# A change to a kernel

A Trainium2 kernel in raw Bass. Each change is traced through the code before it is run; then its result is given, and at the end why.

## The inputs

From the reference program:

~~~python
kernel_name = 'mk_sandwich_d1_jaxref_r8_30a805'
_drawn_inputs = setup_inputs
def setup_inputs(seed: int=0):
    np.random.seed(seed)
    _w = jnp.asarray
    def _L0_attn_setup():
        import jax, jax.numpy as jnp
        import numpy as np
        import math
        D_MODEL = 256
        N_HEADS = 16
        D_HEAD = D_MODEL // N_HEADS
        key = jax.random.key(seed)
        ks = jax.random.split(key, 6)
        B, S, D = (4, 256, D_MODEL)
        scale = 1.0 / math.sqrt(D)
        x = jax.random.normal(ks[0], (B, S, D), dtype=jnp.float32)
        Wq = jax.random.normal(ks[1], (D, D), dtype=jnp.float32) * scale
        Wk = jax.random.normal(ks[2], (D, D), dtype=jnp.float32) * scale
        Wv = jax.random.normal(ks[3], (D, D), dtype=jnp.float32) * scale
        Wo = jax.random.normal(ks[4], (D, D), dtype=jnp.float32) * scale
        bo = jax.random.normal(ks[5], (D,), dtype=jnp.float32) * 0.01
        return {'x': x, 'Wq': Wq, 'Wk': Wk, 'Wv': Wv, 'Wo': Wo, 'bo': bo}
    _L0_attn_in = _L0_attn_setup()
    def _L0_ffn_setup():
        import jax, jax.numpy as jnp
        import numpy as np
        B, S, D, H = (4, 256, 256, 1024)
        def fwht(x):
            orig_shape = x.shape
            n = orig_shape[-1]
            x = x.reshape(-1, n)
            h = 1
            while h < n:
                xb = x.reshape(-1, n // (2 * h), 2, h)
                a = xb[:, :, 0, :]
                b = xb[:, :, 1, :]
                x = jnp.stack([a + b, a - b], axis=2).reshape(-1, n)
                h *= 2
            scale = jnp.asarray(1.0 / np.sqrt(n), dtype=x.dtype)
            return (x * scale).reshape(orig_shape)
        key = jax.random.key(seed)
        kx, k1, k2, k3 = jax.random.split(key, 4)
        x = jax.random.normal(kx, (B, S, D), dtype=jnp.float32)
        W1 = jax.random.normal(k1, (H, D), dtype=jnp.float32) * (1.0 / np.sqrt(D))
        W2 = jax.random.normal(k2, (D, H), dtype=jnp.float32) * (1.0 / np.sqrt(H))
        W3 = jax.random.normal(k3, (H, D), dtype=jnp.float32) * (1.0 / np.sqrt(D))
        return {'x': x, 'W1': W1, 'W2': W2, 'W3': W3}
    _L0_ffn_in = _L0_ffn_setup()
    _d = {'L0_attn_x': _L0_attn_in['x'], 'L0_attn_Wq': _L0_attn_in['Wq'], 'L0_attn_Wk': _L0_attn_in['Wk'], 'L0_attn_Wv': _L0_attn_in['Wv'], 'L0_attn_Wo': _L0_attn_in['Wo'], 'L0_attn_bo': _L0_attn_in['bo'], 'L0_ffn_W1': _L0_ffn_in['W1'], 'L0_ffn_W2': _L0_ffn_in['W2'], 'L0_ffn_W3': _L0_ffn_in['W3']}
    _x0 = _d['L0_attn_x']
    _d['L0_attn_x'] = jax.random.normal(jax.random.fold_in(jax.random.key(seed), 1), (4, 1024, 256), dtype=_x0.dtype)
    del _x0
    return _d
def setup_inputs(seed=0):
    import zlib
    import numpy as np
    out = dict(_drawn_inputs(seed))
    spreads = {}
    factors = {}
    for name, (base, spread) in spreads.items():
        noise = np.random.default_rng([zlib.crc32(name.encode()), seed]).standard_normal(out[name].shape)
        drawn = base * np.exp(spread * noise) if base else spread * noise
        out[name] = jnp.asarray(drawn.astype(out[name].dtype))
    for name, factor in factors.items():
        out[name] = (out[name] * factor).astype(out[name].dtype)
    return out
~~~

## The kernel

This version passes the check below. Parts that the changes do not touch are left out, as marked.

~~~python
from contextlib import ExitStack
import concourse.bass as bass
from concourse import mybir
F32 = mybir.dt.float32
F32R = mybir.dt.float32r
BF16 = mybir.dt.bfloat16
ALU = mybir.AluOpType
ACT = mybir.ActivationFunctionType
AX = mybir.AxisListType
P = 128
B, S, D, H = 4, 1024, 256, 1024
HEADS, DH = 16, 16
HG = 4
KC = D // P
QT = 256
NQ = B * S // QT
NT = B * HEADS // HG
NF = H // P
EPS = 1e-5
SCALE = 0.25
NEG = -1e30
CH = 512
LEAD = 16
MB = 3
STEPS = [(c, kb) for c in range(S // CH) for kb in range(4 * c + 4)]
PIECES = [(p, i, r) for c in range(2) for r in range(c + 1) for p in range(2) for i in range(4 * c, 4 * c + 4)]
NS, NM = len(STEPS), len(PIECES)
M_AT = [0, 3, 3, 2, 2, 2, 2, 2, 3, 2, 2, 1]
M_FROM = [sum(M_AT[:s]) for s in range(NS)]
class Plan:
    def __init__(self, uses, halves, places, lo_before, lo_after):
        self.uses = uses
        self.halves = halves
        self.read = {halves.get(u, at): u for at, u in uses.items()}
        self.hi = {u[1]: 2 * at[0] + at[1] + 2 for at, u in uses.items() if u[0] == "ffn"}
        self.lo_before, self.lo_after = lo_before, lo_after
        self.places = places
FULL = Plan(
    {(0, 0): ("ffn", 0), (0, 1): ("ffn", 1), (1, 0): ("maxT", 1), (1, 1): ("ffn", 2), (2, 0): ("ffn", 3),
     (2, 1): ("lnT", 0), (3, 0): ("ffn", 4), (3, 1): ("qk", 0), (4, 0): ("ffn", 5), (4, 1): ("qk", 1),
     (5, 0): ("attn", 0), (5, 1): ("maxT", 0), (6, 0): ("ffn", 6), (7, 0): ("ffn", 7),
     (8, 0): ("down", 0), (10, 0): ("ln2T", 0), (11, 0): ("v", 0)},
    {("down", 0): (9, 1), ("v", 0): (11, 1)},
    {"reciprocals": (2, 0), "normalise_o": (3, 1), "oc_hi": (4, 0), "oc_lo": (4, 1), "stats_an": (5, 1), "rstd_an": 6, "shift_an": (6, 1),
     "an": (7, 0), "x1": 7, "stats_x1": (8, 0), "rstd_x1": 8, "xn2": (9, 0)},
    {1: (0,), 5: (4,), 6: (5,), 7: (6,), 8: (7,)}, {1: (1,), 2: (2,), 3: (3,)})
LATE = Plan(
    {(0, 0): ("ffn", 0), (0, 1): ("ffn", 1), (1, 0): ("maxT", 1), (1, 1): ("ffn", 2), (2, 1): ("ffn", 3),
     (3, 1): ("ffn", 4), (4, 1): ("ffn", 5), (5, 0): ("attn", 0), (5, 1): ("maxT", 0), (6, 0): ("ffn", 6),
     (7, 0): ("ffn", 7), (8, 0): ("down", 0), (10, 0): ("ln2T", 0)},
    {("down", 0): (9, 1)}, FULL.places, FULL.lo_before, FULL.lo_after)
EARLY = Plan(
    {(1, 0): ("maxT", 1), (2, 1): ("lnT", 0), (3, 1): ("qk", 0), (4, 0): ("qk", 1), (4, 1): ("v", 0),
     (5, 1): ("maxT", 0)}, {}, {}, {}, {})
TAIL = Plan(
    {(0, 0): ("ffn", 0), (0, 1): ("ffn", 1), (1, 0): ("ffn", 2), (1, 1): ("ffn", 3), (2, 0): ("ffn", 4),
     (2, 1): ("attn", 0), (3, 0): ("ffn", 5), (3, 1): ("ffn", 6), (4, 0): ("ffn", 7), (8, 0): ("down", 0),
# ... lines 58 to 62 left out
FRONT_USES = [("lnT", 0), ("v", 0), ("qk", 0), ("qk", 1)]
def plan_of(second, maxima, front, wo_stage):
    if not (second or maxima):
        return TAIL
    return EARLY if not wo_stage else FULL if front else LATE
def uses_of(second, maxima, front, wo_stage, ffn_stage):
    has = {("maxT", 1): second, ("maxT", 0): maxima, "lnT": front, "qk": front, "v": front, "attn": wo_stage, "ln2T": wo_stage,
           "ffn": ffn_stage, "down": ffn_stage}
    uses = plan_of(second, maxima, front, wo_stage or ffn_stage).uses
    order = [uses[k] for k in sorted(uses)]
    return {u: n for n, u in enumerate(u for u in order if has.get(u, has.get(u[0])))}
def ring(maxima):
    return 2 if maxima else 2 + MB
def diagonal(s):
    c, kb = STEPS[s]
    return kb >= 4 * c
def span(s):
    c, kb = STEPS[s]
    q0 = max(CH * c, P * kb)
    return q0, CH * (c + 1) - q0
def piece(k):
    p, i, r = PIECES[k]
    k0 = 512 * r
    w = min(512, P * (i + 1) - k0)
    return p, i, r, k0, w, k0 + w == P * (i + 1)
# ... lines 88 to 100 left out
def block(nc, x, wqT, wkT, wvT, woT, bo, w1T, w3T, w2T, had, ident, upper, out):
    ctx = ExitStack()
    with ctx:
        def sb(name, shape, dt=F32):
            return ctx.enter_context(nc.sbuf_tensor(name, shape, dt))
        def sem(name):
            return ctx.enter_context(nc.semaphore(name))
        qk_dram = nc.dram_tensor("qk_scratch", [B, 4, 3, P, S], F32).ap()
        o_dram = nc.dram_tensor("o_scratch", [B, 2, HEADS, 32, CH], F32).ap()
        r_dram = nc.dram_tensor("r_scratch", [NQ, HEADS, QT], F32).ap()
# ... lines 111 to 116 left out
        wqk = [sb(f"wqk_{n}", [P, KC, 2 * D], F32R) for n in ("hi", "lo")]
        wv = [sb(f"wv_{n}", [P, KC, D], F32R) for n in ("hi", "lo")]
        wo = [sb(f"wo_{n}", [P, KC, D], F32R) for n in ("hi", "lo")]
        bo_r = [sb(f"bo_{n}", [1, D], F32R) for n in ("hi", "lo")]
        ones = sb("ones", [1, P], F32R)
        w13 = [sb(f"w13_{n}", [P, 2, KC, H], F32R) for n in ("hi", "lo")]
        w2 = [sb(f"w2_{n}", [P, NF, D], F32R) for n in ("hi", "lo")]
        xa = sb("xa", [P, 2, D])
        xn = sb("xn", [P, 2, D])
        xT = [sb(f"xT_{n}", [P, KC, QT], F32R) for n in ("hi", "lo")]
        qk = [sb(f"qk_{n}", [P, 4, QT], F32R) for n in ("hi", "lo")]
# ... lines 128 to 130 left out
        Vg = [sb(f"Vg{i}", [P, S // P, HG, 32]) for i in range(2)]
        Pt = sb("Pt", [P, 2, HG, CH])
# ... lines 133 to 140 left out
        oT = [sb(f"oT_{n}", [P, KC, QT], F32R) for n in ("hi", "lo")]
# ... lines 142 to 145 left out
        nT = [sb(f"nT_{n}", [P, KC, QT], F32R) for n in ("hi", "lo")]
        hh = [sb(f"hh_{n}", [P, NF, QT], F32R) for n in ("hi", "lo")]
# ... lines 148 to 155 left out
        hadF, upF, bo_row = On[:, 0, 0:P], On[:, 0, P:2 * P], On[0:1, 1, 0:D]
# ... lines 157 to 161 left out
        raw_w13 = flat.rearrange("p (m k n) -> p m k n", m=2, k=KC)
        def w13_part(half, t):
            return w13[half][:].rearrange("p m k n -> p (m k n)")[:, bass.ds(1024 * t, 1024)]
        Sp = ctx.enter_context(nc.psum_tensor("Sp", [P, 2, 512], F32))
        Vp = ctx.enter_context(nc.psum_tensor("Vp", [P, 512], F32))
        XMp = ctx.enter_context(nc.psum_tensor("XMp", [P, 2 + MB, 512], F32))
        Xp, Mp = XMp, XMp[:, 2:2 + MB, :]
        def X2(bank):
            return Xp[:, bank, :].rearrange("p (j d) -> p j d", j=2)
# ... lines 171 to 174 left out
        small_set = sem("small_set")
        spare_set = sem("spare_set")
        bf_set = sem("bf_set")
        hi_set = sem("hi_set")
# ... lines 179 to 193 left out
        stacked = [{part: [sem(f"stacked{n}_{part}{p}") for p in range(2)] for part in ("Q0", "K0", "Q1", "K1")}
                   for n in range(2)]
        vg_set = sem("vg_set")
# ... lines 197 to 199 left out
        s_full, exp_done = sem("s_full"), sem("exp_done")
        p_masked = sem("p_masked")
        pv_done = sem("pv_done")
        o_copy = sem("o_copy")
# ... lines 204 to 214 left out
        def after(s, n):
            return n + LEAD if any(s is l for l in led) else n
# ... lines 217 to 221 left out
            def load_xa(a):
                sp.wait_ge(a_xn, after(a_xn, a))
                sp.dma_start(xa[:], x_rows[a % NQ]).then_inc(xa_in, 16)
            def store_qk(a):
                sp.wait_ge(a_qkhi, after(a_qkhi, 2 * a + 2))
                sp.wait_ge(a_qklo, after(a_qklo, 2 * a + 2))
                cols = bass.ds((a % 4) * QT, QT)
                for half, m0_, m1_, slot in ((0, 0, 4, 0), (1, 0, 2, 1), (0, 0, 2, 2), (0, 2, 4, 1), (1, 2, 4, 2)):
                    sp.dma_start(qk_dram[a // 4, m0_:m1_, slot, :, cols].rearrange("m p t -> p m t"),
                                 qk[half][:, m0_:m1_, :].bitcast(F32)).then_inc(qk_out, 16)
# ... lines 232 to 247 left out
            def maxima_rows(t, par, c):
                sp.wait_ge(m_row, after(m_row, 2 * t + c + 1))
                for h in range(HG):
                    row = 64 * (h % 2) + 48
                    sp.dma_start(Qs[par][row:row + 2, h // 2, c * CH:(c + 1) * CH].bitcast(F32),
                                 mrow[8 * h:8 * h + 8, c, :].bitcast(F32)).then_inc(mrow_in[c], 16)
            def store_o(t, c):
                sp.wait_ge(o_copy, after(o_copy, 2 * t + c + 1))
                sp.dma_start(o_dram[t // 4, c, bass.ds((t % 4) * HG, HG)].rearrange("h r q -> (h r) q"),
                             On[:, c, :]).then_inc(o_out[c], 16)
            def load_denominators(c, units):
                sp.wait_ge(c_dr, after(c_dr, c))
                for o in o_out:
                    sp.wait_ge(o, after(o, 16 * units))
                q = c % 4
                sp.dma_start(dn[:], o_dram[(c // 4) % B, q // 2, :, DH, bass.ds((q % 2) * QT, QT)]
                             .rearrange("h (a b) -> h a b", b=32)).then_inc(dn_in, 16)
            def load_o(c, par):
                sp.wait_ge(c_attn, after(c_attn, c))
                sp.wait_ge(c_x1, after(c_x1, c))
                sp.dma_start(xc, x_rows[c]).then_inc(xc_in, 16)
                q = c % 4
                for k in range(KC):
                    sp.dma_start(oc[:, k, :], o_dram[c // 4, q // 2, 8 * k:8 * k + 8, 0:DH,
                                                     bass.ds((q % 2) * QT, QT)]).then_inc(oc_in, 16)
            def spread_reciprocals(c):
                sp.wait_ge(c_dr, after(c_dr, c + 1))
                sp.dma_start(r_dram[c].rearrange("h (a b) -> (h a) b", b=32), dr[:]).then_inc(rd_out, 16)
                sp.wait_ge(c_attn, after(c_attn, c))
                sp.wait_ge(rd_out, 16 * (c + 1))
                for k in range(KC):
                    sp.dma_start(rb[:, k, :], r_dram[c, 8 * k:8 * k + 8].rearrange("h (o t) -> h o t", o=1)
                                 .to_broadcast([8, DH, QT])).then_inc(rb_in, 16)
            def store_y(c):
                sp.wait_ge(f_y, after(f_y, c + 1))
                sp.dma_start(out_rows[c], yo).then_inc(y_out, 16)
# ... lines 284 to 341 left out
            def bodies(t, *rest):
                body(t, *rest)
                if isinstance(t, int) and t == -1:
                    sp.wait_ge(w2_set, 1)
                    for m, src in enumerate((w1T, w3T)):
                        sp.dma_start(raw_w13[:, m], src.rearrange("(k p) n -> p k n", p=P)).then_inc(w13_in, 16)
# ... lines 348 to 361 left out
        def _(pe):
            def split_products(dst, left, right, lcols, rcols, k_chunks, stop=True):
                n = 0
                for lh, rh in ((0, 0), (0, 1), (1, 0)):
                    for k in range(k_chunks):
                        mm = nc.tensor.matmul(dst, left[lh][:, k, lcols], right[rh][:, k, rcols],
                                              start=(n == 0), stop=stop and n == 3 * k_chunks - 1)
                        n += 1
                return mm
            def x_read(kind, j, a, t, c, f):
                s, n = {"lnT": lambda: (a_lo, a + 1), "qk": lambda: (a_qklo, 2 * a + j + 1),
                        "v": lambda: (a_vout, a + 1), "maxT": lambda: (m_row, 2 * (t - j) + j + 1),
                        "attn": lambda: (c_raw, c + 1), "ln2T": lambda: (c_lo, c + 1),
                        "ffn": lambda: (f_h, 8 * f + j + 1), "down": lambda: (f_raw, f + 1)}[kind]()
                pe.wait_ge(s, after(s, n))
            def x_part(kind, j, bank, i, a, t, c, f):
                half = Xp[:, bank, i * QT:(i + 1) * QT]
                if kind == "lnT":
                    if i == 0:
                        pe.wait_ge(a_xn, after(a_xn, a + 1))
                    for k in range(2):
                        mm = nc.tensor.transpose(half[:, k * P:(k + 1) * P], xn[:, k, i * P:(i + 1) * P], identF[:])
                    done = a_T
                elif kind == "qk":
                    if i == 0:
                        pe.wait_ge(a_hi, a + 1)
                        pe.wait_ge(a_lo, a + 1)
                    m = 2 * j + i
                    mm = split_products(half, wqk, xT, slice(m * P, (m + 1) * P), slice(0, QT), KC)
                    done = a_qk
                elif kind == "v":
                    if i == 0:
                        pe.wait_ge(a_hi, a + 1)
                        pe.wait_ge(a_lo, a + 1)
                    mm = split_products(half, xT, wv, slice(i * P, (i + 1) * P), slice(0, D), KC)
                    done = a_v
                elif kind == "maxT":
                    if i == 1:
                        return
                    pe.wait_ge(m_cat, 2 * (t - j) + j + 1)
                    nc.tensor.matmul(Xp[0:32, bank, 0:P], mcat[:, j].rearrange("p h n i -> p (h n i)").bitcast(F32),
                                     identF[:], start=True, stop=True).then_inc(m_T, 1)
                    return
                elif kind == "attn":
                    if i == 0:
                        pe.wait_ge(c_ohi, c + 1)
                        pe.wait_ge(c_olo, c + 1)
                    split_products(half, oT, wo, slice(i * P, (i + 1) * P), slice(0, D), KC, stop=False)
                    for n in range(2):
                        mm = nc.tensor.matmul(half, ones[0:1, :], bo_r[n][0:1, :], start=False, stop=(n == 1))
                    done = c_attn
                elif kind == "ln2T":
                    if i == 0:
                        pe.wait_ge(c_xn2, c + 1)
                    for k in range(2):
                        mm = nc.tensor.transpose(half[:, k * P:(k + 1) * P], xn2[:, k, i * P:(i + 1) * P], identF[:])
                    done = c_T
                elif kind == "ffn":
                    if j == 0 and i == 0:
                        pe.wait_ge(c_hi, f + 1)
                        pe.wait_ge(c_lo, after(c_lo, f + 1))
                    mm = split_products(half, [w13[h][:, i] for h in range(2)], nT, slice(j * P, (j + 1) * P),
                                        slice(0, QT), KC)
                    done = f_gu
                elif kind == "down":
                    for k in range(NF):
                        if i == 0:
                            pe.wait_ge(f_lo, after(f_lo, 8 * f + k + 1))
                        for n, (lh, rh) in enumerate(((0, 0), (0, 1), (1, 0))):
                            mm = nc.tensor.matmul(half, hh[lh][:, k, i * P:(i + 1) * P], w2[rh][:, k, :],
                                                  start=(k == 0 and n == 0), stop=(k == NF - 1 and n == 2))
                    done = f_down
                if i == 1:
                    mm.then_inc(done, 1)
            def max_piece(t, par, k):
                p, i, r, k0, w, diag = piece(k)
                for part in {0: ("Q0", "K0"), 4: ("Q0", "K0"), 8: ("Q1",), 12: ("Q1",), 16: ("K1",), 20: ("K1",)}.get(k, ()):
                    pe.wait_ge(stacked[par][part][p], 32 * (t // 2 + 1))
                for half in range(2):
                    lo, n = 64 * half, 2 * k + half
                    if not (isinstance(t, int) and t == 0 and n < MB):
                        pe.wait_ge(m_red, after(m_red, 2 * NM * t + n - MB + 1))
                    mm = nc.tensor.matmul(Mp[:, n % MB, 0:w], Qs[par][lo:lo + 48, p, i * P:(i + 1) * P],
                                          Ks[par][lo:lo + 48, p, k0:k0 + w], start=True, stop=not diag)
                    if not diag:
                        mm.then_inc(m_full, 1)
                if diag:
                    for half in range(2):
                        nc.tensor.matmul(Mp[:, (2 * k + half) % MB, w - P:w], identB[:], maskB[:],
                                         start=False, stop=True).then_inc(m_full, 1)
            def scores(t, par, s, p):
                c, kb = STEPS[s]
                q0, n = span(s)
                if kb == 0 and p == 0:
                    pe.wait_ge(mrow_in[c], after(mrow_in[c], 64 * (t + 1)))
                pe.wait_ge(exp_done, after(exp_done, 2 * NS * t + 2 * s + p))
                for half in range(2):
                    lo = 64 * half
                    mm = nc.tensor.matmul(Sp[:, half, 0:n], Ks[par][lo:lo + 50, p, kb * P:(kb + 1) * P],
                                          Qs[par][lo:lo + 50, p, q0:q0 + n], start=True, stop=True)
                mm.then_inc(s_full, 1)
            def pv(t, par, s, part, parts=1):
                c, kb = STEPS[s]
                _, n = span(s)
                lo, hi = part * n // parts, (part + 1) * n // parts
                if part == 0:
                    if s == 0:
                        pe.wait_ge(vg_set, after(vg_set, t + 1))
                    if kb == 0:
                        pe.wait_ge(o_copy, after(o_copy, 2 * t + c))
                    if diagonal(s):
                        pe.wait_ge(p_masked, 8 * t + kb + 1)
                    else:
                        pe.wait_ge(exp_done, after(exp_done, 2 * NS * t + 2 * s + 2))
                for h in range(HG):
                    mm = nc.tensor.matmul(Vp[32 * h:32 * h + 32, CH - n + lo:CH - n + hi], Vg[par][:, kb, h, :],
                                          Pt[:, s % 2, h, lo:hi], start=(kb == 0), stop=(kb == 4 * c + 3))
                if part == parts - 1:
                    mm.then_inc(pv_done, 1)
            def first_uses(t, second, maxima, front, wo_stage, ffn_stage):
                if second:
                    pe.wait_ge(m_row, after(m_row, 2 * t + 1))
                pe.wait_ge(a_vout, after(a_vout, t + 5 if front else NQ))
                if not maxima:
                    pe.wait_ge(m_red, after(m_red, 2 * NM * NT))
                if front:
                    pe.wait_ge(a_qklo, after(a_qklo, 2 * (t + 5)))
                if wo_stage or ffn_stage:
                    pe.wait_ge(c_lo, after(c_lo, t - 4))
                if ffn_stage:
                    pe.wait_ge(f_raw, after(f_raw, t - 5))
            def body(t, par, second, maxima, front, wo_stage, ffn_stage):
# ... lines 494 to 496 left out
                first_uses(t, second, maxima, front, wo_stage, ffn_stage)
                def use_half(s, place, i):
                    for at, u in plan.uses.items():
                        if u not in numbers or (s, place) != (plan.halves.get(u, at) if i else at):
                            continue
                        n = numbers[u]
                        if i == 0 and n >= ring(maxima):
                            x_read(*order[n - ring(maxima)], *counts)
                        x_part(*u, n % ring(maxima), i, *counts)
                for s in range(NS):
                    m = list(range(M_FROM[s], M_FROM[s] + M_AT[s])) if maxima else []
                    for place in range(2):
                        if len(m) > place:
                            max_piece(t + 1, (par + 1) % 2, m[place])
                        if second:
                            scores(t, par, s, place)
                        use_half(s, place, 0)
                        if place == 1 and len(m) > 2:
                            max_piece(t + 1, (par + 1) % 2, m[2])
                        use_half(s, place, 1)
                        if second and s:
                            parts = 1 if wo_stage or diagonal(s - 1) or STEPS[s - 1][1] == 0 else 2
                            if parts == 2 or place == 1:
                                pv(t, par, s - 1, place if parts == 2 else 0, parts)
                if second:
                    pv(t, par, NS - 1, 0)
            pe.wait_ge(consts_in, 16 * 5)
            pe.wait_ge(hi_set, 4)
            pe.wait_ge(lo_set, 4)
            pe.wait_ge(small_set, 1)
            for a in range(0, 4):
                for n, u in enumerate(FRONT_USES):
# ... lines 529 to 536 left out
            for c in range(NF):
# ... lines 538 to 541 left out
                if c % 4 == 3:
                    mm.then_inc(had_done, 1)
            pe.wait_ge(had_out, 2)
            def bodies(t, *rest):
                if isinstance(t, int) and t == 4:
                    pe.wait_ge(w2_set, 1)
                    pe.wait_ge(lo_set, 5)
                    pe.wait_ge(w13_set, 4)
                body(t, *rest)
            each_body(bodies)
        @blk.scalar
        def _(act):
            def copy(dst, src, **kw):
                return nc.scalar.activation(dst, src, ACT.Copy, **kw)
            def x_reader(kind, j, bank, a, t, c, f, reused=True, maxima=True):
                whole = Xp[:, bank, :]
                if kind == "lnT":
                    act.wait_ge(a_T, after(a_T, a + 1))
                    act.wait_ge(a_v, after(a_v, a))
                    act.wait_ge(a_qk, after(a_qk, 2 * a))
                    copy(xT[0][:].rearrange("p k t -> p (k t)"), whole).then_inc(a_hi, 1)
                elif kind == "qk":
                    act.wait_ge(a_qk, after(a_qk, 2 * a + j + 1))
                    if j == 0:
                        act.wait_ge(qk_out, after(qk_out, 80 * a))
                    copy(qk[0][:, 2 * j:2 * j + 2, :], X2(bank)).then_inc(a_qkhi, 1)
                elif kind == "v":
                    act.wait_ge(a_v, after(a_v, a + 1))
                    if reused:
                        act.wait_ge(vg_set, after(vg_set, a - 4))
                    copy(v_all[:, bass.ds(2 * (a % 8), 2), :], X2(bank)).then_inc(a_vout, 1)
                elif kind == "maxT":
                    u = t - j
                    act.wait_ge(m_T, after(m_T, 2 * u + j + 1))
                    act.wait_ge(mrow_in[j], after(mrow_in[j], 64 * u))
                    copy(mrow[:, j, :], Xp[0:32, bank, 0:P]).then_inc(m_row, 1)
                elif kind == "attn":
                    act.wait_ge(c_attn, after(c_attn, c + 1))
                    act.wait_ge(c_x1, after(c_x1, c))
                    copy(an, X2(bank)).then_inc(c_raw, 1)
                elif kind == "ln2T":
                    act.wait_ge(c_T, after(c_T, c + 1))
                    act.wait_ge(f_gu, after(f_gu, 8 * c))
                    copy(nT[0][:].rearrange("p k t -> p (k t)"), whole).then_inc(c_hi, 1)
                elif kind == "ffn":
                    act.wait_ge(f_gu, after(f_gu, 8 * f + j + 1))
                    if j >= 2 and not maxima:
                        act.wait_ge(f_w, 8 * f + j - 1)
                    nc.scalar.activation(th[:, j % 2, :], Xp[:, bank, 0:QT], ACT.Tanh, scale=0.5).then_inc(f_th, 1)
                elif kind == "down":
                    act.wait_ge(f_down, after(f_down, f + 1))
                    act.wait_ge(f_y, after(f_y, f))
                    copy(yr, X2(bank)).then_inc(f_raw, 1)
            def hidden_hi(f, j):
                act.wait_ge(f_h, 8 * f + j + 1)
                if j == 0:
                    act.wait_ge(f_down, after(f_down, f))
                copy(hh[0][:, j, :], hf[:, j % 2, :]).then_inc(f_hi, 1)
            def normalise(n, tile, count, s_nmr, done):
                act.wait_ge(s_nmr, count + 1)
                for i in range(2):
                    last = nc.scalar.activation(tile[:, i, :], tile[:, i, :], ACT.Identity, bias=nmr[:, n, i:i + 1],
                                                scale=rs[:, n, i:i + 1])
                last.then_inc(done, 1)
            def exps(t, s, p):
                _, n = span(s)
                act.wait_ge(s_full, after(s_full, 2 * NS * t + 2 * s + p + 1))
                if p == 0:
                    act.wait_ge(pv_done, after(pv_done, NS * t + s - 1))
                nc.scalar.activation(Pt[:, s % 2, 2 * p:2 * p + 2, 0:n], Sp[:, :, 0:n], ACT.Exp,
                                     scale=SCALE).then_inc(exp_done, 1)
            def copy_o(t, c):
                act.wait_ge(pv_done, after(pv_done, NS * t + 4 + 8 * c))
                act.wait_ge(o_out[c], after(o_out[c], 16 * t))
                copy(On[:, c, :], Vp[:, :]).then_inc(o_copy, 1)
            def body(t, par, second, maxima, front, wo_stage, ffn_stage):
                numbers, plan = uses_of(second, maxima, front, wo_stage, ffn_stage), plan_of(second, maxima, front, wo_stage)
                for s in range(NS):
                    for place in range(2):
# ... lines 621 to 626 left out
                        if wo_stage and (s, place) == plan.places["oc_hi"]:
                            act.wait_ge(c_on, after(c_on, t - 3))
                            copy(oT[0][:], oc).then_inc(c_ohi, 1)
                        if wo_stage and (s, place) == plan.places["an"]:
                            normalise(1, an, t - 4, c_nmr, c_an)
                        if second and s == 5 and place == 0:
                            copy_o(t, 0)
                        u = plan.read.get((s, place))
                        if u in numbers:
                            x_reader(*u, numbers[u] % ring(maxima), t + 5, t + 1, t - 4, t - 5, maxima=maxima)
                    if isinstance(t, int) and t == -1 and s == 8:
                        act.wait_ge(fly, 12)
                        copy(w2[0][:], had_b).then_inc(w2_hi, 1)
                    if second and front and not wo_stage and s == 8:
                        act.wait_ge(w13_in, 32)
                        copy(w13_part(0, t), flat[:, bass.ds(1024 * t, 1024)]).then_inc(w13_hi, 1)
                if second:
                    copy_o(t, 1)
                if ffn_stage:
                    normalise(3, yr, t - 5, f_nmr, f_yn)
            act.wait_ge(proj_in, 48)
            copy(wqk[0][:, :, 0:D], raw_q).then_inc(hi_set, 1)
            copy(wqk[0][:, :, D:2 * D], raw_k).then_inc(hi_set, 1)
            copy(wv[0][:], raw_v).then_inc(hi_set, 1)
            act.wait_ge(consts_in, 16 * 5)
            copy(bo_r[0][:], bo_row).then_inc(hi_set, 1)
            copy(wo[0][:], raw_wo).then_inc(hi_set, 1)
            for a in range(0, 4):
                for n, u in enumerate(FRONT_USES):
# ... lines 656 to 662 left out
        def _(dve):
            def minus_hi(dst, src, hi):
                return nc.vector.tensor_tensor(dst, src, hi.bitcast(F32), ALU.subtract)
            def stats(n, src, k, s_st, s_mv, s_ve):
                for i in range(2):
                    last = nc.vector.bn_stats(st6[:, n, i, :], src[:, i, :])
                last.then_inc(s_st, 1)
                dve.wait_ge(s_st, k + 1)
                nc.vector.memset(spare[0:1, 0:1], 0.0)
                for i in range(2):
                    last = nc.vector.bn_aggr(mv[:, n, i, :], st6[:, n, i, :])
                last.then_inc(s_mv, 1)
                dve.wait_ge(s_mv, k + 1)
                nc.vector.tensor_scalar(ve[:, n, :], mv[:, n, :, 1], EPS, None, ALU.add).then_inc(s_ve, 1)
            def apply_ln(n, dst, src, done):
                for i in range(2):
                    last = nc.vector.tensor_scalar(dst[:, i, :], src[:, i, :], mv[:, n, i, 0:1], rs[:, n, i:i + 1],
                                                   ALU.subtract, ALU.mult)
                last.then_inc(done, 1)
            def front_stats(a, early=False):
                if not early:
                    dve.wait_ge(xa_in, 16 * (a - 4))
                stats(0, x_early[:, a] if early else xa, a, a_st, a_mv, a_ve)
            def front_ln(a, early=False):
                dve.wait_ge(a_rs, a + 1)
                dve.wait_ge(a_T, after(a_T, a))
                apply_ln(0, xn, x_early[:, a] if early else xa, a_xn)
            def shift(n, s_rs, k, done):
                dve.wait_ge(s_rs, k)
                nc.vector.scalar_tensor_tensor(nmr[:, n, :], mv[:, n, :, 0], -1.0, rs[:, n, :], ALU.mult, ALU.mult)\
                  .then_inc(done, 1)
            def reciprocals(c):
                dve.wait_ge(dn_in, 16 * (c + 1))
                nc.vector.reciprocal(dr[:], dn[:]).then_inc(c_dr, 1)
            def normalise_o(c):
                dve.wait_ge(rb_in, after(rb_in, 32 * (c + 1)))
                dve.wait_ge(oc_in, 32 * (c + 1))
                nc.vector.tensor_tensor(oc, oc, rb, ALU.mult).then_inc(c_on, 1)
            def x_reader(kind, j, bank, a, t, c, f):
                whole = Xp[:, bank, :]
                if kind == "lnT":
                    dve.wait_ge(a_hi, a + 1)
                    minus_hi(xT[1][:].rearrange("p k t -> p (k t)"), whole, xT[0][:].rearrange("p k t -> p (k t)"))\
                        .then_inc(a_lo, 1)
                elif kind == "qk":
                    dve.wait_ge(a_qkhi, after(a_qkhi, 2 * a + j + 1))
                    minus_hi(qk[1][:, 2 * j:2 * j + 2, :], X2(bank), qk[0][:, 2 * j:2 * j + 2, :])\
                        .then_inc(a_qklo, 1)
                elif kind == "ln2T":
                    dve.wait_ge(c_hi, c + 1)
                    minus_hi(nT[1][:].rearrange("p k t -> p (k t)"), whole, nT[0][:].rearrange("p k t -> p (k t)"))\
                        .then_inc(c_lo, 1)
                elif kind == "ffn":
                    dve.wait_ge(f_th, 8 * f + j + 1)
                    dve.wait_ge(f_lo, after(f_lo, 8 * f + j - 1 if j >= 2 else 8 * f))
                    nc.vector.scalar_tensor_tensor(hw[:, j % 2, :], th[:, j % 2, :], 1.0, Xp[:, bank, 0:QT], ALU.add, ALU.mult)\
                      .then_inc(f_w, 1)
                    dve.wait_ge(f_w, 8 * f + j + 1)
                    nc.vector.tensor_tensor(hf[:, j % 2, :], hw[:, j % 2, :], Xp[:, bank, QT:2 * QT], ALU.mult)\
                      .then_inc(f_h, 1)
            def reduce_piece(t, k):
                p, i, r, k0, w, diag = piece(k)
                for half in range(2):
                    n = 2 * k + half
                    dve.wait_ge(m_full, 2 * NM * t + n + 1)
                    h = 2 * p + half
                    dst = m0[:, h, i:i + 1] if r == 0 else m1[:, h, i - 4:i - 3]
                    nc.vector.tensor_reduce(dst, Mp[:, n % MB, 0:w], AX.X, ALU.max, negate=True).then_inc(m_red, 1)
            def join_maxima(t, c):
                dve.wait_ge(m_red, after(m_red, 2 * NM * t + (2 * NM if c else 16)))
                q = slice(4 * c, 4 * c + 4)
                if c:
                    nc.vector.tensor_tensor(m0[:, :, q], m0[:, :, q], m1[:], ALU.min).then_inc(m_all, 1)
                    dve.wait_ge(m_all, t + 1)
                dve.wait_ge(m_T, after(m_T, 2 * t + c - 1))
                nc.vector.tensor_copy(mcat[:, c, :, 0, :], m0[:, :, q]).then_inc(m_hi, 1)
                dve.wait_ge(m_hi, 2 * t + c + 1)
                minus_hi(mcat[:, c, :, 1, :], m0[:, :, q], mcat[:, c, :, 0, :]).then_inc(m_cat, 1)
            def body(t, par, second, maxima, front, wo_stage, ffn_stage):
                numbers, plan = uses_of(second, maxima, front, wo_stage, ffn_stage), plan_of(second, maxima, front, wo_stage)
                c, f = t - 4, t - 5
                for s in range(NS):
                    m = list(range(M_FROM[s], M_FROM[s] + M_AT[s])) if maxima else []
                    for place in range(2):
                        if front and (s, place) == (1, 0) and not (isinstance(t, int) and t == -1):
                            front_stats(t + 5)
# ... lines 749 to 773 left out
                        if wo_stage and (s, place) == plan.places["stats_x1"]:
                            if plan.places["x1"] is None:
                                dve.wait_ge(c_an, c + 1)
                                dve.wait_ge(xc_in, 16 * (c + 1))
                                nc.vector.tensor_tensor(x1[par], an, xc, ALU.add).then_inc(c_x1, 1)
                            dve.wait_ge(c_x1, after(c_x1, c + 1))
                            stats(2, x1[par], 2 * c + 1, c_st, c_mv, c_ve)
# ... lines 781 to 784 left out
                        if ffn_stage and (s, place) == (10, 1):
                            dve.wait_ge(f_raw, after(f_raw, f + 1))
                            stats(3, yr, f, f_st, f_mv, f_ve)
                    if len(m) > 2:
                        reduce_piece(t + 1, m[2])
                if second and not maxima:
                    reciprocals(c + 1)
            nc.vector.memset(mhalf[:], -0.5)
            nc.vector.memset(ones[:].bitcast(F32), 1.0)
            for i in range(2):
                nc.vector.memset(Ks[i][32:64, :, :].bitcast(F32), 1.0)
                nc.vector.memset(Ks[i][96:128, :, :].bitcast(F32), 1.0)
                nc.vector.memset(Vg[i][:, :, :, DH:32], 1.0)
            nc.vector.memset(spare[:], 0.0).then_inc(small_set, 1)
            dve.wait_ge(x_first, 16)
            front_stats(0, early=True)
            front_ln(0, early=True)
            dve.wait_ge(proj_in, 48)
            for n, (dst, src, hi) in enumerate(((wqk[1][:, :, 0:D], raw_q, wqk[0][:, :, 0:D]),
                                                (wqk[1][:, :, D:2 * D], raw_k, wqk[0][:, :, D:2 * D]),
                                                (wv[1][:], raw_v, wv[0][:]),
                                                (bo_r[1][:], bo_row, bo_r[0][:]),
                                                (wo[1][:], raw_wo, wo[0][:]))):
                dve.wait_ge(hi_set, n + 1)
                minus_hi(dst, src, hi).then_inc(lo_set, 1)
            nc.vector.tensor_copy(identB[:], identF[:]).then_inc(bf_set, 1)
            nc.vector.tensor_scalar(maskB[:], upF, NEG, None, ALU.mult).then_inc(bf_set, 1)
            dve.wait_ge(x_rest, 64)
            for a in range(0, 4):
# ... lines 814 to 820 left out
        def _(pool):
            def rstd(n, s_ve, s_rs, k):
                pool.wait_ge(s_ve, k + 1)
                nc.gpsimd.tensor_tensor(rs[:, n, :], ve[:, n, :], mhalf[:], ALU.pow).then_inc(s_rs, 1)
            def place_v(t, par, quarters):
                pool.wait_ge(a_vout, after(a_vout, quarters))
                if not (isinstance(t, int) and t < 2):
                    pool.wait_ge(pv_done, after(pv_done, NS * (t - 1)))
                src = v_all[:, bass.ds(8 * ((t // 4) % 2), 8), bass.ds(64 * (t % 4), 64)]\
                    .rearrange("p k (h d) -> p k h d", h=HG)
                nc.gpsimd.tensor_copy(Vg[par][:, :, :, 0:DH], src).then_inc(vg_set, 1)
            def mask(t, s):
                pool.wait_ge(exp_done, after(exp_done, 2 * NS * t + 2 * s + 2))
                nc.gpsimd.tensor_tensor(spare_p[0:1, s + 1:s + 2], spare_p[0:1, 0:1], spare_p[0:1, 0:1],
                                        ALU.add)
                v = Pt[:, s % 2, :, 0:P]
                nc.gpsimd.affine_select(out=v, in_=v, compare_op=ALU.is_ge, fill=0.0, base=0,
                                        pattern=[[0, HG], [1, P]], channel_multiplier=-1).then_inc(p_masked, 1)
            def hidden_lo(f, j):
                pool.wait_ge(f_hi, 8 * f + j + 1)
                if j == 0:
                    pool.wait_ge(f_down, after(f_down, f))
                nc.gpsimd.tensor_tensor(hh[1][:, j, :], hf[:, j % 2, :], hh[0][:, j, :].bitcast(F32), ALU.subtract)\
                  .then_inc(f_lo, 1)
# ... lines 845 to 898 left out
def kernel(**inputs):
# ... lines 900 to 916 left out
    for name, a in arrays.items():
        a = np.ascontiguousarray(a)
        feeds[f"in_{name}"] = a
        args.append(nc.dram_tensor(f"in_{name}", a.shape, mybir.dt.from_np(a.dtype), kind="ExternalInput").ap())
    out = nc.dram_tensor("out_0", (B, S, D), F32, kind="ExternalOutput").ap()
# ... lines 922 to 925 left out
~~~

## The check

Each version is built for the chip and then run in the instruction-level simulator with its race detector on. The run must end, and the outputs must be finite and agree with the reference within bounds. A version can fail by a data race, a semaphore race, a deadlock, NaN or inf, wrong values, a read of memory that it has not written, or a refusal by the build. The simulator fills memory that was never written with NaN and refuses most reads of bytes that still belong to an earlier tile.

## Change 1, to the kernel above

~~~diff
--- before.py
+++ after.py
@@ -23,10 +23,16 @@
 LEAD = 16
 MB = 3
 STEPS = [(c, kb) for c in range(S // CH) for kb in range(4 * c + 4)]
-PIECES = [(p, i, r) for c in range(2) for r in range(c + 1) for p in range(2) for i in range(4 * c, 4 * c + 4)]
+FIRST = [(p, i, 0) for p in range(2) for i in range(4)]
+CROSS = [(p, i, 1) for p in range(2) for i in range(4, 8)]
+WHOLE = [(p, i, 0) for p in range(2) for i in range(4, 8)]
+PIECES = FIRST + [CROSS[0], CROSS[1], CROSS[2], WHOLE[0], CROSS[3], WHOLE[1], CROSS[4], WHOLE[2], CROSS[5], WHOLE[3],
+                  CROSS[6], CROSS[7]] + WHOLE[4:]
 NS, NM = len(STEPS), len(PIECES)
-M_AT = [0, 3, 3, 2, 2, 2, 2, 2, 3, 2, 2, 1]
-M_FROM = [sum(M_AT[:s]) for s in range(NS)]
+NEEDS = {k: [part for part in ("Q0", "K0", "Q1", "K1") if part in need and not any(part in n for n in before)]
+         for k, need, before in ((k, ("Q0" if i < 4 else "Q1", f"K{r}"),
+                                  [("Q0" if j < 4 else "Q1", f"K{q}") for o, j, q in PIECES[:k] if o == p])
+                                 for k, (p, i, r) in enumerate(PIECES))}
 class Plan:
     def __init__(self, uses, halves, places, lo_before, lo_after):
         self.uses = uses
@@ -36,22 +42,22 @@
         self.lo_before, self.lo_after = lo_before, lo_after
         self.places = places
 FULL = Plan(
-    {(0, 0): ("ffn", 0), (0, 1): ("ffn", 1), (1, 0): ("maxT", 1), (1, 1): ("ffn", 2), (2, 0): ("ffn", 3),
+    {(0, 0): ("ffn", 0), (0, 1): ("ffn", 1), (1, 2): ("maxT", 1), (1, 1): ("ffn", 2), (2, 0): ("ffn", 3),
      (2, 1): ("lnT", 0), (3, 0): ("ffn", 4), (3, 1): ("qk", 0), (4, 0): ("ffn", 5), (4, 1): ("qk", 1),
-     (5, 0): ("attn", 0), (5, 1): ("maxT", 0), (6, 0): ("ffn", 6), (7, 0): ("ffn", 7),
+     (5, 0): ("attn", 0), (5, 2): ("maxT", 0), (6, 0): ("ffn", 6), (7, 0): ("ffn", 7),
      (8, 0): ("down", 0), (10, 0): ("ln2T", 0), (11, 0): ("v", 0)},
     {("down", 0): (9, 1), ("v", 0): (11, 1)},
     {"reciprocals": (2, 0), "normalise_o": (3, 1), "oc_hi": (4, 0), "oc_lo": (4, 1), "stats_an": (5, 1), "rstd_an": 6, "shift_an": (6, 1),
      "an": (7, 0), "x1": 7, "stats_x1": (8, 0), "rstd_x1": 8, "xn2": (9, 0)},
     {1: (0,), 5: (4,), 6: (5,), 7: (6,), 8: (7,)}, {1: (1,), 2: (2,), 3: (3,)})
 LATE = Plan(
-    {(0, 0): ("ffn", 0), (0, 1): ("ffn", 1), (1, 0): ("maxT", 1), (1, 1): ("ffn", 2), (2, 1): ("ffn", 3),
-     (3, 1): ("ffn", 4), (4, 1): ("ffn", 5), (5, 0): ("attn", 0), (5, 1): ("maxT", 0), (6, 0): ("ffn", 6),
+    {(0, 0): ("ffn", 0), (0, 1): ("ffn", 1), (1, 2): ("maxT", 1), (1, 1): ("ffn", 2), (2, 1): ("ffn", 3),
+     (3, 1): ("ffn", 4), (4, 1): ("ffn", 5), (5, 0): ("attn", 0), (5, 2): ("maxT", 0), (6, 0): ("ffn", 6),
      (7, 0): ("ffn", 7), (8, 0): ("down", 0), (10, 0): ("ln2T", 0)},
     {("down", 0): (9, 1)}, FULL.places, FULL.lo_before, FULL.lo_after)
 EARLY = Plan(
-    {(1, 0): ("maxT", 1), (2, 1): ("lnT", 0), (3, 1): ("qk", 0), (4, 0): ("qk", 1), (4, 1): ("v", 0),
-     (5, 1): ("maxT", 0)}, {}, {}, {}, {})
+    {(1, 2): ("maxT", 1), (2, 1): ("lnT", 0), (3, 1): ("qk", 0), (4, 0): ("qk", 1), (4, 1): ("v", 0),
+     (5, 2): ("maxT", 0)}, {}, {}, {}, {})
 TAIL = Plan(
     {(0, 0): ("ffn", 0), (0, 1): ("ffn", 1), (1, 0): ("ffn", 2), (1, 1): ("ffn", 3), (2, 0): ("ffn", 4),
      (2, 1): ("attn", 0), (3, 0): ("ffn", 5), (3, 1): ("ffn", 6), (4, 0): ("ffn", 7), (8, 0): ("down", 0),
@@ -117,8 +123,8 @@
         wqk = [sb(f"wqk_{n}", [P, KC, 2 * D], F32R) for n in ("hi", "lo")]
         wv = [sb(f"wv_{n}", [P, KC, D], F32R) for n in ("hi", "lo")]
         wo = [sb(f"wo_{n}", [P, KC, D], F32R) for n in ("hi", "lo")]
-        bo_r = [sb(f"bo_{n}", [1, D], F32R) for n in ("hi", "lo")]
-        ones = sb("ones", [1, P], F32R)
+        bo_r = [sb(f"bo_{n}", [P, D], F32R) for n in ("hi", "lo")]
+        ones = sb("ones", [P, P], F32R)
         w13 = [sb(f"w13_{n}", [P, 2, KC, H], F32R) for n in ("hi", "lo")]
         w2 = [sb(f"w2_{n}", [P, NF, D], F32R) for n in ("hi", "lo")]
         xa = sb("xa", [P, 2, D])
@@ -408,7 +414,7 @@
                         pe.wait_ge(c_olo, c + 1)
                     split_products(half, oT, wo, slice(i * P, (i + 1) * P), slice(0, D), KC, stop=False)
                     for n in range(2):
-                        mm = nc.tensor.matmul(half, ones[0:1, :], bo_r[n][0:1, :], start=False, stop=(n == 1))
+                        mm = nc.tensor.matmul(half, ones[:], bo_r[n][:], start=False, stop=(n == 1))
                     done = c_attn
                 elif kind == "ln2T":
                     if i == 0:
@@ -435,7 +441,7 @@
                     mm.then_inc(done, 1)
             def max_piece(t, par, k):
                 p, i, r, k0, w, diag = piece(k)
-                for part in {0: ("Q0", "K0"), 4: ("Q0", "K0"), 8: ("Q1",), 12: ("Q1",), 16: ("K1",), 20: ("K1",)}.get(k, ()):
+                for part in NEEDS[k]:
                     pe.wait_ge(stacked[par][part][p], 32 * (t // 2 + 1))
                 for half in range(2):
                     lo, n = 64 * half, 2 * k + half
@@ -445,6 +451,8 @@
                                           Ks[par][lo:lo + 48, p, k0:k0 + w], start=True, stop=not diag)
                     if not diag:
                         mm.then_inc(m_full, 1)
+            def mask_piece(k):
+                _, _, _, _, w, diag = piece(k)
                 if diag:
                     for half in range(2):
                         nc.tensor.matmul(Mp[:, (2 * k + half) % MB, w - P:w], identB[:], maskB[:],
@@ -460,24 +468,21 @@
                     mm = nc.tensor.matmul(Sp[:, half, 0:n], Ks[par][lo:lo + 50, p, kb * P:(kb + 1) * P],
                                           Qs[par][lo:lo + 50, p, q0:q0 + n], start=True, stop=True)
                 mm.then_inc(s_full, 1)
-            def pv(t, par, s, part, parts=1):
+            def pv(t, par, s):
                 c, kb = STEPS[s]
                 _, n = span(s)
-                lo, hi = part * n // parts, (part + 1) * n // parts
-                if part == 0:
-                    if s == 0:
-                        pe.wait_ge(vg_set, after(vg_set, t + 1))
-                    if kb == 0:
-                        pe.wait_ge(o_copy, after(o_copy, 2 * t + c))
-                    if diagonal(s):
-                        pe.wait_ge(p_masked, 8 * t + kb + 1)
-                    else:
-                        pe.wait_ge(exp_done, after(exp_done, 2 * NS * t + 2 * s + 2))
+                if s == 0:
+                    pe.wait_ge(vg_set, after(vg_set, t + 1))
+                if kb == 0:
+                    pe.wait_ge(o_copy, after(o_copy, 2 * t + c))
+                if diagonal(s):
+                    pe.wait_ge(p_masked, 8 * t + kb + 1)
+                else:
+                    pe.wait_ge(exp_done, after(exp_done, 2 * NS * t + 2 * s + 2))
                 for h in range(HG):
-                    mm = nc.tensor.matmul(Vp[32 * h:32 * h + 32, CH - n + lo:CH - n + hi], Vg[par][:, kb, h, :],
-                                          Pt[:, s % 2, h, lo:hi], start=(kb == 0), stop=(kb == 4 * c + 3))
-                if part == parts - 1:
-                    mm.then_inc(pv_done, 1)
+                    mm = nc.tensor.matmul(Vp[32 * h:32 * h + 32, CH - n:CH], Vg[par][:, kb, h, :],
+                                          Pt[:, s % 2, h, 0:n], start=(kb == 0), stop=(kb == 4 * c + 3))
+                mm.then_inc(pv_done, 1)
             def first_uses(t, second, maxima, front, wo_stage, ffn_stage):
                 if second:
                     pe.wait_ge(m_row, after(m_row, 2 * t + 1))
@@ -504,22 +509,20 @@
                             x_read(*order[n - ring(maxima)], *counts)
                         x_part(*u, n % ring(maxima), i, *counts)
                 for s in range(NS):
-                    m = list(range(M_FROM[s], M_FROM[s] + M_AT[s])) if maxima else []
                     for place in range(2):
-                        if len(m) > place:
-                            max_piece(t + 1, (par + 1) % 2, m[place])
+                        if maxima:
+                            max_piece(t + 1, (par + 1) % 2, 2 * s + place)
                         if second:
                             scores(t, par, s, place)
-                        use_half(s, place, 0)
-                        if place == 1 and len(m) > 2:
-                            max_piece(t + 1, (par + 1) % 2, m[2])
-                        use_half(s, place, 1)
-                        if second and s:
-                            parts = 1 if wo_stage or diagonal(s - 1) or STEPS[s - 1][1] == 0 else 2
-                            if parts == 2 or place == 1:
-                                pv(t, par, s - 1, place if parts == 2 else 0, parts)
+                        if maxima:
+                            mask_piece(2 * s + place)
+                        for spot in (0,) if place == 0 else (1, 2):
+                            use_half(s, spot, 0)
+                            use_half(s, spot, 1)
+                        if second and s and place == 1:
+                            pv(t, par, s - 1)
                 if second:
-                    pv(t, par, NS - 1, 0)
+                    pv(t, par, NS - 1)
             pe.wait_ge(consts_in, 16 * 5)
             pe.wait_ge(hi_set, 4)
             pe.wait_ge(lo_set, 4)
@@ -631,9 +634,10 @@
                             normalise(1, an, t - 4, c_nmr, c_an)
                         if second and s == 5 and place == 0:
                             copy_o(t, 0)
-                        u = plan.read.get((s, place))
-                        if u in numbers:
-                            x_reader(*u, numbers[u] % ring(maxima), t + 5, t + 1, t - 4, t - 5, maxima=maxima)
+                        for spot in (0,) if place == 0 else (1, 2):
+                            u = plan.read.get((s, spot))
+                            if u in numbers:
+                                x_reader(*u, numbers[u] % ring(maxima), t + 5, t + 1, t - 4, t - 5, maxima=maxima)
                     if isinstance(t, int) and t == -1 and s == 8:
                         act.wait_ge(fly, 12)
                         copy(w2[0][:], had_b).then_inc(w2_hi, 1)
@@ -649,7 +653,8 @@
             copy(wqk[0][:, :, D:2 * D], raw_k).then_inc(hi_set, 1)
             copy(wv[0][:], raw_v).then_inc(hi_set, 1)
             act.wait_ge(consts_in, 16 * 5)
-            copy(bo_r[0][:], bo_row).then_inc(hi_set, 1)
+            act.wait_ge(small_set, 1)
+            copy(bo_r[0][0:1, :], bo_row).then_inc(hi_set, 1)
             copy(wo[0][:], raw_wo).then_inc(hi_set, 1)
             for a in range(0, 4):
                 for n, u in enumerate(FRONT_USES):
@@ -742,7 +747,7 @@
                 numbers, plan = uses_of(second, maxima, front, wo_stage, ffn_stage), plan_of(second, maxima, front, wo_stage)
                 c, f = t - 4, t - 5
                 for s in range(NS):
-                    m = list(range(M_FROM[s], M_FROM[s] + M_AT[s])) if maxima else []
+                    m = (2 * s, 2 * s + 1) if maxima else ()
                     for place in range(2):
                         if front and (s, place) == (1, 0) and not (isinstance(t, int) and t == -1):
                             front_stats(t + 5)
@@ -785,12 +790,13 @@
                         if ffn_stage and (s, place) == (10, 1):
                             dve.wait_ge(f_raw, after(f_raw, f + 1))
                             stats(3, yr, f, f_st, f_mv, f_ve)
-                    if len(m) > 2:
-                        reduce_piece(t + 1, m[2])
                 if second and not maxima:
                     reciprocals(c + 1)
             nc.vector.memset(mhalf[:], -0.5)
-            nc.vector.memset(ones[:].bitcast(F32), 1.0)
+            nc.vector.memset(ones[:].bitcast(F32), 0.0)
+            nc.vector.memset(ones[0:1, :].bitcast(F32), 1.0)
+            for n in range(2):
+                nc.vector.memset(bo_r[n][:].bitcast(F32), 0.0)
             for i in range(2):
                 nc.vector.memset(Ks[i][32:64, :, :].bitcast(F32), 1.0)
                 nc.vector.memset(Ks[i][96:128, :, :].bitcast(F32), 1.0)
@@ -803,7 +809,7 @@
             for n, (dst, src, hi) in enumerate(((wqk[1][:, :, 0:D], raw_q, wqk[0][:, :, 0:D]),
                                                 (wqk[1][:, :, D:2 * D], raw_k, wqk[0][:, :, D:2 * D]),
                                                 (wv[1][:], raw_v, wv[0][:]),
-                                                (bo_r[1][:], bo_row, bo_r[0][:]),
+                                                (bo_r[1][0:1, :], bo_row, bo_r[0][0:1, :]),
                                                 (wo[1][:], raw_wo, wo[0][:]))):
                 dve.wait_ge(hi_set, n + 1)
                 minus_hi(dst, src, hi).then_inc(lo_set, 1)
~~~

### Trace

1. Hunks in order.
   - `PIECES` is reordered into FIRST, then CROSS mixed with WHOLE; `M_AT` and `M_FROM` go; `NEEDS` appears.
   - `Three plans move ` `("maxT", 1)` to (1, 2) and `("maxT", 0)` to (5, 2).
   - `bo_r` and `ones` grow to 128 partitions, and the bias matmul contracts over 128.
   - `max_piece` waits by `NEEDS[k]`, and the diagonal mask moves to `mask_piece` (Mp banks, `m_full`).
   - `pv` loses its two-part form (Vp, `pv_done`).
   - The PE body issues pieces 2s and 2s+1 in step s, with spots 1 and 2 at place 1.
   - The ACT body reads both spots; ACT waits `small_set` before the bias copy.
   - DVE takes `m = (2 * s, 2 * s + 1)`, drops the third reduce, and adds memsets of `ones` and `bo_r`.

2. Piece counts. FIRST, CROSS and WHOLE have 8 each, so NM = 24, and NS = 4 + 8 = 12. Two pieces per step cover 0 to 23 exactly. The mixed part is C0 C1 C2 W0 C3 W1 C4 W2 C5 W3 C6 C7 W4..W7, which names all 16 once. `join_maxima(t, 0)` waits for 16 reduces, and FIRST is still pieces 0 to 7, finished at step 3 as under the old 0, 3, 3, 2. That closes the constant 16.

3. Do the maxima land correctly? `dst = m0[...] if r == 0 else m1[:, h, i - 4:i - 3]` is indexed by (p, i, r), not by k. CROSS i=4 has w = 128 and is diagonal; WHOLE i=4 has w = 512, ends at 512 rather than 640, and is not. The next tile's pieces 0 and 1 now start in step 0, possibly before `join_maxima(t, 1)`. They write m0 columns 0 and 1; that join uses columns 4 to 7 and m1. The first m1 write is piece 8 in step 4, after maxT 1 needs the join at step 1. No clash.

4. `NEEDS`. k=0 gives Q0, K0 for p=0; k=4 the same for p=1; k=8 is C0 = (0,4,1), giving Q1, K1; k=14 is C4 = (1,4,1), giving Q1, K1. W0 needs Q1 and K0, both already waited for p=0. Every operand is covered. The comprehension only uses the global `PIECES` and its own loop variables.

5. Can the earlier waits hang? Q0/K0 for p=0 move from (1, 0) to (0, 0); K1 for p=0 from (8, 0) to (4, 0), and for p=1 from (9, 1) to (7, 0). The loads are in left-out SP lines. At (1, 0) the old wait stood ahead of maxT 1, so that load cannot sit behind `maxima_rows(t, par, 1)`. The p=1 wait now at (2, 0) is still after maxT 1. K1 ahead of maxT 0 at (5, 2) would hang if its load were queued behind work of step 5; no printed line shows that. This stays open as a risk, without a failure shown.

6. Mp ring with the split mask. Piece k uses banks 2k%3 and (2k+1)%3. For k=1: banks 2 and 0; half 0 (n=2) needs `m_red` at base+0, half 1 (n=3) needs base+1, the reduce of piece 0's first half. Its mask was issued at the previous place. For k=11 (W0) `m_full` comes from `max_piece`; for k=12 from `mask_piece(12)`, issued before `max_piece(13)`. So increments still go in n order, and matmuls complete in program order. Last trip, k=23: n=46 and 47 wait for base+44 and base+45, the reduces through n=44, piece 22's first half.

7. Does the mask accumulate on its own group? Between `start=True` and the mask only `scores` runs, writing `Sp`, a different bank. The Trainium skill says a first matmul clears bits only in its own bank and quadrants, so the group survives.

8. Does waiting in `scores` before the mask form a cycle? Scores at (s, p) wait for the exps of earlier places. Those need earlier scores and, for p=0, pv(s-2), issued at place 1 of step s-1. A cycle would need an earlier exp to depend on the reduce of the current piece. Earlier ACT readers depend on X uses of earlier spots, whose DVE readers belong to earlier places. The exact DVE order inside a place is left out; the printed waits give no cycle.

9. pv. `exps(s, 0)` wants `NS*t+s-1`, so pv through s-2, present. `copy_o(t, 0)` at step 5 wants +4: pv(3) is issued in step 4. pv(4) waits `o_copy` 2t+1 in step 5, and ACT runs that copy at step 5, place 0. Pt slot s%2 remains guarded by the same counts. Closed.

10. X ring after the move. FULL order: ffn0, ffn1, ffn2, maxT1, ffn3, lnT, ffn4, qk0, ffn5, qk1, attn, maxT0, ffn6, ffn7, down, and so on. ffn2 (n=2) waits `f_h` for ffn0; maxT1 (n=3, bank 1) for ffn1; ffn3 (n=4) for ffn2; lnT for maxT1's `m_row`. Sorted keys equal issue order (0, then 1, then 2), and ACT's reader uses the same `numbers`.

11. `th` with maxima has no `f_w` wait on ACT, so the ring must protect it. ffn2 overwrites th[0]; it needs ffn0 consumed, and its PE wait is now ffn0's `f_h`, which follows `f_w`. ffn3 overwrites th[1] and waits on ffn2's `f_h` (8f+3), beyond ffn1. In LATE, ffn4 (n=5) waits only for maxT1, yet needs ffn2 consumed; ffn3 before it on PE waited for exactly that. ffn5 (n=6) waits ffn3. FULL's ffn6 needs ffn4 and attn waited ffn5; ffn7 needs ffn5, same wait. ACT inherits these through `f_gu`. Closed.

12. maxT waits. PE at (1, 2) waits `m_cat` 2t+2; DVE needs only piece reduces of the previous body plus `m_T`. Before that, piece 3 needs reduces through piece 2's first half, whose masks PE has issued. Score step 4 needs `mrow_in[1]`, after step 1. EARLY with t=-1 lacks maxT1, and `has` drops it. DVE's `x_reader` has no maxT branch, so spot 2 is only needed on ACT. The placing of `join_maxima` is left out.

13. Bias. `ones` is zero except row 0, and both `bo_r` halves are zero outside row 0, so 127 rows add 0·0. All rows are written before `small_set`; ACT waits `small_set` 1 before its row, DVE writes the lo row after `hi_set` 4. PE waits `hi_set` 4, `lo_set` 4 and `small_set` 1. DVE reaches `small_set` with no wait, so ACT's new wait cannot hang. The two `ones` memsets overlap on one engine, neither reading; the Trainium skill calls the VectorE queue strict FIFO and holds back the next op until the pipe drains, so the row of 1.0 lands last. Space does not grow, since a one-row tensor already takes its bytes on all partitions.

14. Weighing. Counts, banks, `th` protection and bias bytes all close. The remaining danger is the earlier K1 wait at (4, 0) against the unseen SP order, which would be a deadlock; next, a detector complaint about the overlapping memsets. The riskiest new access is th reuse under the swapped ring, closed by `x_read`'s `8 * f + j + 1`. The forecast is a pass.

Verdict before the run: it passes the check (chance of passing: 77 in 100).

### Result

The version failed with a data race.

~~~text
RaceCondition: Single-core race (core 0)
WRITE(ones) without proper synchronization with prior op WRITE(ones) which is DVE instruction #2, but this WRITE is only synchronized with DVE instructions through #0.
Prior Instruction I-11673 : DVE Memset out=[dt.float32@ones_set:[[128, 128], [1, 128]]] mode=Const constant=0 
Current Instruction I-11674 : DVE Memset out=[dt.float32@ones_set:[[128, 1], [1, 128]]] mode=Const constant=1065353216 
~~~

## Trying a fix

The message names two DVE memsets of `ones`: I-11673, instruction #2, writes 0 to 128 partitions, and I-11674 writes 1065353216, the bits of 1.0, to one partition. The second is synchronized with DVE only through #0, so nothing orders it after #2. The lines are `nc.vector.memset(ones[:].bitcast(F32), 0.0)` and the row memset that the change put behind it, with no wait between. Step 13 met this overlap but relied on queue order, which the check does not accept. A repair needs one write per byte, or a wait or an explicit drain between the two memsets. `bo_r` is already zero outside row 0, so `ones` may be 1.0 everywhere: the extra 127 rows still add 1.0 times 0. One memset keeps the 128-row contraction and needs no semaphore. The row writes over the `bo_r` memsets follow `small_set` on ACT, and `hi_set` 4 on DVE.

~~~diff
--- before.py
+++ after.py
@@ -794,6 +794,5 @@
                     reciprocals(c + 1)
             nc.vector.memset(mhalf[:], -0.5)
-            nc.vector.memset(ones[:].bitcast(F32), 0.0)
-            nc.vector.memset(ones[0:1, :].bitcast(F32), 1.0)
+            nc.vector.memset(ones[:].bitcast(F32), 1.0)
             for n in range(2):
                 nc.vector.memset(bo_r[n][:].bitcast(F32), 0.0)
~~~

Each byte of `ones` is now written once, so the reported pair is gone, and PE still waits `small_set` before reading it. The bias product stays exact because both `bo_r` halves are zero outside row 0. The patch adds no count and no space. The race stopped the run early, so a later fault could have been hidden: the earlier K1 waits against left-out SP lines, or the reordered X and Mp uses. These weigh moderately against a pass. Chance of passing: 79 in 100.

The patched version passed the check.

The run confirms that the single fill ends the race on `ones` and that no second fault was hidden behind it, the earlier K1 waits included; the patched version was not run on a chip. The patch cures the fault, because no byte of `ones` is written twice. It adds no wait, keeps the 128-row contraction and gives up only the zero rows of `ones`, which the zero rows of `bo_r` make unnecessary. The printed code shows no other place to mend.

## Why change 1 failed

The rule comes from the message: for the race detector, program order on DVE does not order two overlapping writes, so a wait, direct or through another engine, or an explicit drain must order them. Before the change `ones` was written by one memset, and its readers on PE waited for `small_set`.

For a chip the case is unclear, not run. The Trainium skill calls the VectorE queue strict FIFO, which suggests that the row of 1.0 lands last. But it says that an op that is not held starts before the pipe has emptied, and by its model the second memset, with no input and an output in the same start quadrant, is not held. It also says that the pipe drain is no data-visibility fence, with stale same-engine reads measured. Those measurements are of reads after writes, and this pair is a write after a write.

The trace in hindsight. Step 13 went wrong. It saw the very pair, "The two `ones` memsets overlap on one engine, neither reading", and closed it on "the Trainium skill calls the VectorE queue strict FIFO and holds back the next op until the pipe drains". It assumed that the checker takes queue order as completion order. Its words about the pipe drain are also too strong, since the second memset is not held. The printed code shows the discipline as well: `dve.wait_ge(f_w, 8 * f + j + 1)` sits between two DVE ops that share `hw`, and `dve.wait_ge(m_all, t + 1)` between two that share `m0`.

Step 14 then named "a detector complaint about the overlapping memsets" only second to an unseen load order. Its statement that the bias bytes close rests on step 13 and falls with it. The K1 waits that it ranked first hung nowhere: the patched version keeps them and passes. Step 7 said that only `scores` runs between `start=True` and the mask; the second half's own `start=True` matmul also runs there, but in another Mp bank, so its conclusion stands. Steps 2, 6 and 11, on piece counts, Mp banks and `th` reuse, hold.

To carry over. When a raw Bass change initialises a buffer by a full fill followed by a partial overwrite, check for a wait or an explicit drain between the two writes even on one engine; the race detector does not accept VectorE queue order for overlapping writes.
